# Reordering the last shared-expert down projection, its residual add and the PE warm-up matmuls around the routing tables

A Trainium2 kernel in raw Bass, reviewed for correctness before it was run.

## The reference

~~~python
import numpy as np
import jax
import jax.numpy as jnp
def _softmax(x, axis=-1):
    return jax.nn.softmax(x, axis=axis)
def _gelu(x):
    return jax.nn.gelu(x, approximate=True)
def _silu(x):
    return jax.nn.silu(x)
def _sigmoid(x):
    return jax.nn.sigmoid(x)
def _layernorm(x, axis=-1, eps=1e-05):
    m = jnp.mean(x, axis=axis, keepdims=True)
    v = jnp.var(x, axis=axis, keepdims=True)
    return (x - m) / jnp.sqrt(v + eps)
def _scatter_add(tgt, idx, src, axis=0):
    return tgt.at[idx].add(src)
def _segment_sum(src, seg, n):
    return jax.ops.segment_sum(src, seg, n)
kernel_name = 'mk_seq_preln_d1_jaxref_r8_8492e7'
def setup_inputs(seed: int=0):
    np.random.seed(seed)
    _w = jnp.asarray
    def _L0_attn_setup():
        import jax, jax.numpy as jnp
        import numpy as np
        from jax import lax
        NUM_LEVELS = 2
        NUM_HEADS = 16
        LN_EPS = 1e-05
        ATTN_EPS = 1e-06
        def dwconv(x, filt):
            C = x.shape[-1]
            return lax.conv_general_dilated(x, filt[:, None, :], window_strides=(1,), padding='SAME', dimension_numbers=('NWC', 'WIO', 'NWC'), feature_group_count=C)
        def linear_attention(x, num_heads):
            B, N, C = x.shape
            d = C // num_heads
            h = x.reshape(B, N, num_heads, d)
            q = jax.nn.elu(h) + 1.0
            k = q
            v = h
            kv = jnp.einsum('bnhd,bnhe->bhde', k, v)
            z = k.sum(axis=1)
            num = jnp.einsum('bnhd,bhde->bnhe', q, kv)
            den = jnp.einsum('bnhd,bhd->bnh', q, z)[..., None] + ATTN_EPS
            return (num / den).reshape(B, N, C)
        def layer_norm(x, gamma, beta):
            mu = jnp.mean(x, axis=-1, keepdims=True)
            var = jnp.mean(jnp.square(x - mu), axis=-1, keepdims=True)
            return (x - mu) * lax.rsqrt(var + LN_EPS) * gamma + beta
        key = jax.random.key(seed)
        ks = jax.random.split(key, 7)
        B, S, C, K = (8, 512, 128, 4)
        x = jax.random.normal(ks[0], (B, S, C), dtype=jnp.float32)
        scale = 1.0 / np.sqrt(K)
        h_filter = jax.random.normal(ks[1], (K, C), dtype=jnp.float32) * scale
        g_filter = jax.random.normal(ks[2], (K, C), dtype=jnp.float32) * scale
        h_synth = jax.random.normal(ks[3], (K, C), dtype=jnp.float32) * scale
        g_synth = jax.random.normal(ks[4], (K, C), dtype=jnp.float32) * scale
        norm_gamma = jnp.ones((C,), dtype=jnp.float32)
        norm_beta = jnp.zeros((C,), dtype=jnp.float32)
        return {'x': x, 'h_filter': h_filter, 'g_filter': g_filter, 'h_synth': h_synth, 'g_synth': g_synth, 'norm_gamma': norm_gamma, 'norm_beta': norm_beta}
    _L0_attn_in = _L0_attn_setup()
    def _L0_ffn_setup():
        import jax, jax.numpy as jnp
        import numpy as np
        import math
        E = 16
        TOP_K = 2
        D = 128
        F = 512
        SH = 256
        key = jax.random.key(seed)
        ks = jax.random.split(key, 10)
        s = lambda k, shape, fan: jax.random.normal(k, shape, jnp.float32) / np.sqrt(fan)
        return {'x': jax.random.normal(ks[0], (32, 32, D), jnp.float32), 'gate_w': s(ks[1], (E, D), D), 'up_w': s(ks[2], (E, F, D), D), 'up_b': s(ks[3], (E, F), D), 'gw': s(ks[4], (E, F, D), D), 'gb': s(ks[5], (E, F), D), 'down_w': s(ks[6], (E, D, F), F), 'down_b': s(ks[7], (E, D), F), 'sh_gate_w': s(ks[8], (SH, D), D), 'sh_up_w': s(ks[9], (SH, D), D), 'sh_down_w': s(jax.random.fold_in(key, 11), (D, SH), SH)}
    _L0_ffn_in = _L0_ffn_setup()
    _d = {'L0_attn_x': _L0_attn_in['x'], 'L0_attn_h_filter': _L0_attn_in['h_filter'], 'L0_attn_g_filter': _L0_attn_in['g_filter'], 'L0_attn_h_synth': _L0_attn_in['h_synth'], 'L0_attn_g_synth': _L0_attn_in['g_synth'], 'L0_attn_norm_gamma': _L0_attn_in['norm_gamma'], 'L0_attn_norm_beta': _L0_attn_in['norm_beta'], 'L0_ffn_gate_w': _L0_ffn_in['gate_w'], 'L0_ffn_up_w': _L0_ffn_in['up_w'], 'L0_ffn_up_b': _L0_ffn_in['up_b'], 'L0_ffn_gw': _L0_ffn_in['gw'], 'L0_ffn_gb': _L0_ffn_in['gb'], 'L0_ffn_down_w': _L0_ffn_in['down_w'], 'L0_ffn_down_b': _L0_ffn_in['down_b'], 'L0_ffn_sh_gate_w': _L0_ffn_in['sh_gate_w'], 'L0_ffn_sh_up_w': _L0_ffn_in['sh_up_w'], 'L0_ffn_sh_down_w': _L0_ffn_in['sh_down_w']}
    _x0 = _d['L0_attn_x']
    _d['L0_attn_x'] = jax.random.normal(jax.random.fold_in(jax.random.key(seed), 1), (2, 1024, 128), dtype=_x0.dtype)
    del _x0
    return _d
def reference(L0_attn_x, L0_attn_h_filter, L0_attn_g_filter, L0_attn_h_synth, L0_attn_g_synth, L0_attn_norm_gamma, L0_attn_norm_beta, L0_ffn_gate_w, L0_ffn_up_w, L0_ffn_up_b, L0_ffn_gw, L0_ffn_gb, L0_ffn_down_w, L0_ffn_down_b, L0_ffn_sh_gate_w, L0_ffn_sh_up_w, L0_ffn_sh_down_w):
    def _L0_attn_ref(x, h_filter, g_filter, h_synth, g_synth, norm_gamma, norm_beta):
        import jax, jax.numpy as jnp
        import numpy as np
        from jax import lax
        NUM_LEVELS = 2
        NUM_HEADS = 16
        LN_EPS = 1e-05
        ATTN_EPS = 1e-06
        def dwconv(x, filt):
            C = x.shape[-1]
            return lax.conv_general_dilated(x, filt[:, None, :], window_strides=(1,), padding='SAME', dimension_numbers=('NWC', 'WIO', 'NWC'), feature_group_count=C)
        def linear_attention(x, num_heads):
            B, N, C = x.shape
            d = C // num_heads
            h = x.reshape(B, N, num_heads, d)
            q = jax.nn.elu(h) + 1.0
            k = q
            v = h
            kv = jnp.einsum('bnhd,bnhe->bhde', k, v)
            z = k.sum(axis=1)
            num = jnp.einsum('bnhd,bhde->bnhe', q, kv)
            den = jnp.einsum('bnhd,bhd->bnh', q, z)[..., None] + ATTN_EPS
            return (num / den).reshape(B, N, C)
        def layer_norm(x, gamma, beta):
            mu = jnp.mean(x, axis=-1, keepdims=True)
            var = jnp.mean(jnp.square(x - mu), axis=-1, keepdims=True)
            return (x - mu) * lax.rsqrt(var + LN_EPS) * gamma + beta
        low = x
        highs = []
        lens = []
        for _ in range(NUM_LEVELS):
            lens.append(low.shape[1])
            l = dwconv(low, h_filter)[:, ::2]
            h = dwconv(low, g_filter)[:, ::2]
            highs.append(h)
            low = l
        low = linear_attention(low, NUM_HEADS)
        for h, L in zip(reversed(highs), reversed(lens)):
            up_l = jnp.repeat(low, 2, axis=1)[:, :L]
            up_h = jnp.repeat(h, 2, axis=1)[:, :L]
            low = dwconv(up_l, h_synth) + dwconv(up_h, g_synth)
        return layer_norm(x + low, norm_gamma, norm_beta)
    def _L0_ffn_ref(x, gate_w, up_w, up_b, gw, gb, down_w, down_b, sh_gate_w, sh_up_w, sh_down_w):
        import jax, jax.numpy as jnp
        import numpy as np
        import math
        E = 16
        TOP_K = 2
        D = 128
        F = 512
        SH = 256
        B, S, Dm = x.shape
        h = x.reshape(-1, Dm)
        T = h.shape[0]
        scores = jax.nn.sigmoid(h @ gate_w.T)
        cap = math.ceil(T / E * TOP_K)
        topk_score, topk_ids = jax.lax.top_k(scores.T, cap)
        xin = h[topk_ids]
        up = jnp.einsum('ecd,efd->ecf', xin, up_w) + up_b[:, None, :]
        g = jnp.einsum('ecd,efd->ecf', xin, gw) + gb[:, None, :]
        eo = jax.nn.silu(g) * up
        eo = jnp.einsum('ecf,edf->ecd', eo, down_w) + down_b[:, None, :]
        flat = (eo * topk_score[..., None]).reshape(-1, Dm)
        out = jnp.zeros_like(h).at[topk_ids.reshape(-1)].add(flat)
        out = out.reshape(B, S, Dm)
        shared = jax.nn.silu(jnp.einsum('bsd,fd->bsf', x, sh_gate_w)) * jnp.einsum('bsd,fd->bsf', x, sh_up_w)
        shared = jnp.einsum('bsf,df->bsd', shared, sh_down_w)
        return out + shared
    x = L0_attn_x
    x = x + _L0_attn_ref(_layernorm(x, axis=-1), L0_attn_h_filter, L0_attn_g_filter, L0_attn_h_synth, L0_attn_g_synth, L0_attn_norm_gamma, L0_attn_norm_beta)
    x = x + _L0_ffn_ref(_layernorm(x, axis=-1), L0_ffn_gate_w, L0_ffn_up_w, L0_ffn_up_b, L0_ffn_gw, L0_ffn_gb, L0_ffn_down_w, L0_ffn_down_b, L0_ffn_sh_gate_w, L0_ffn_sh_up_w, L0_ffn_sh_down_w)
    return x
_drawn_inputs = setup_inputs
def setup_inputs(seed=0):
    import zlib
    import numpy as np
    out = dict(_drawn_inputs(seed))
    spreads = {'L0_attn_norm_gamma': (1.0, 0.2), 'L0_attn_norm_beta': (0.0, 0.1)}
    factors = {}
    for name, (base, spread) in spreads.items():
        noise = np.random.default_rng([zlib.crc32(name.encode()), seed]).standard_normal(out[name].shape)
        drawn = base * np.exp(spread * noise) if base else spread * noise
        out[name] = jnp.asarray(drawn.astype(out[name].dtype))
    for name, factor in factors.items():
        out[name] = (out[name] * factor).astype(out[name].dtype)
    return out
~~~

## The kernel before

This version passed the check below.

Parts that the change does not touch are left out, as marked.

~~~python
from contextlib import ExitStack
import concourse.bass as bass
from concourse import mybir
ALU = mybir.AluOpType
ACT = mybir.ActivationFunctionType
AX = mybir.AxisListType
F32 = mybir.dt.float32
F16 = mybir.dt.float16
BF16 = mybir.dt.bfloat16
I32 = mybir.dt.int32
U32 = mybir.dt.uint32
U16 = mybir.dt.uint16
P = 128
LN_EPS = 1e-5
ATTN_EPS = 1e-6
HEAD = 8
def wavelet_attention_moe(nc, x, packed, weights, shared, down_b, out):
    NB, SEQ, C = x.shape
    TOK = NB * SEQ
    E, _, KINDS, FT, _ = weights.shape
    SHT = shared.shape[1] // KINDS
    CAP = -(-TOK * 2 // E)
    BLK = TOK // 256
    BPB = BLK // NB
    NT = TOK // P
    N1, N2 = SEQ // 2, SEQ // 4
    ROW = C + E
    GBUF = 6
    CH = CAP // P
    BITS = 30
    LOW = 14
    HI = 16
    h_rows = nc.dram_tensor("h_rows", [TOK, ROW], F32)
    ctx = ExitStack()
    with ctx:
        ctx.enter_context(nc.allow_low_precision(reason="exact integers"))
        def sb(name, shape, dt=F32):
            return ctx.enter_context(nc.sbuf_tensor(name, shape, dt))
        def sem(name):
            return ctx.enter_context(nc.semaphore(name))
        bank = [ctx.enter_context(nc.psum_tensor(f"bank{i}", [P, 512], F32)) for i in range(8)]
# ... lines 42 to 102 left out
        SGB = 1024 // CAP
        sgate_e = sgate[:, :, :].rearrange("p t n -> p (t n)").rearrange("p (s n) -> p s n", n=CAP)
        UP_BANKS = [bank[i] for i in (0, 1, 2, 6, 7)]
# ... lines 106 to 179 left out
        s_shdn = sem("s_shdn")
        s_shupe = sem("s_shupe")
        s_shsil = sem("s_shsil")
        s_shhid = sem("s_shhid")
# ... lines 184 to 211 left out
        PHASE = ((1, 0), (0, 1), (1, 1), (0, 2))
        TAPS = (((0, 0), (1, 1), (2, 2)), ((3, 1), (4, 2)))
# ... lines 214 to 216 left out
        NORMS = [("x", 0), ("x", 1), ("t", 0), ("t", 1), ("x1", 0), ("t", 2), ("x1", 1), ("t", 3), ("x1", 2), ("x1", 3)]
# ... lines 218 to 222 left out
        LAST = NT // 4 - 1
# ... lines 224 to 229 left out
        ROUNDS = [b for b in range(BITS - LOW - 2, -1, -2)] + [b for b in range(LOW - 2, -1, -2)]
        PERIOD = 5
        block = ctx.enter_context(nc.Block())
        @block.sync
        def _(sp):
            def load_x(b):
                sp.dma_start(x_tok[:, tiles(b), :].rearrange("p (k r) c -> p k (r c)", r=2),
                             x_v[:, b * BPB:(b + 1) * BPB, :]).then_inc(s_x[b], 16)
            load_x(0)
            sp.dma_start(consts[:, :], packed).then_inc(s_const, 16)
            load_x(1)
            sp.dma_start(sh_wT[:, :, :], shared).then_inc(s_shw, 16)
            for e in range(E):
                sp.dma_start(wT[:, e, :, :, :], weights[e]).then_inc(s_wT[e], 16)
            for b in range(NB):
                sp.wait_ge(s_hna, 2 * (b + 1))
                if b == NB - 1:
                    sp.wait_ge(s_hnv, 1)
                sp.wait_ge(s_hrow, 1)
                sp.dma_start(h_v[:, b * BPB:(b + 1) * BPB, :],
                             hrow[:, tiles(b), :].rearrange("p (k r) c -> p k (r c)", r=2)).then_inc(s_hstore, 16)
            sp.dma_start(down_b_bc[:, :, :].rearrange("p e c -> p (e c)"),
                         down_b.rearrange("e c -> (e c)").partition_broadcast(P)).then_inc(s_db_in, 16)
            for n in range(NT // 4):
                sp.wait_ge(s_base, n + 1)
                sp.dma_start(out_v[:, 2 * n:2 * n + 2, :],
                             x1[:, 4 * n:4 * n + 4, :].rearrange("p (k r) c -> p k (r c)", r=2)).then_inc(s_store, 16)
            sp.wait_ge(s_hstore, 16 * NB)
            sp.wait_ge(s_store, 16 * (NT // 4))
            sp.wait_ge(s_scat, 16 * CH * E)
        @block.gpsimd
        def _(pool):
            step = [0]
            def link(ins):
                step[0] += 1
                ins.then_inc(s_pool, 1)
                pool.wait_ge(s_pool, step[0])
            link(pool.memset(ident[:, :], 0.0))
            pool.affine_select(out=ident[:, :], in_=ident[:, :], compare_op=ALU.not_equal, fill=1.0, base=0,
                               pattern=[[-1, P]], channel_multiplier=1).then_inc(s_ident, 1)
            pool.memset(half_pow[:, :], -0.5)
            pool.memset(xp[:, :, :, 0:1], 0.0)
            pool.memset(xp[:, :, :, N1 + 1:N1 + 2], 0.0)
            pool.memset(l1p[:, :, 0:1], 0.0)
            pool.memset(l1p[:, :, N1 + 1:N1 + 4], 0.0)
            for band, n in ((h1p, N1), (r1p, N1), (h2p, N2), (ap_, N2)):
                pool.memset(band[:, :, 0:1], 0.0)
                last = pool.memset(band[:, :, n + 1:n + 2], 0.0)
            last.then_inc(s_pad, 1)
            link(pool.memset(same8[:, :], 1.0))
            link(pool.affine_select(out=same8[:, :], in_=same8[:, :], compare_op=ALU.is_ge, fill=0.0, base=0,
                                    pattern=[[-8, 16], [0, 8]], channel_multiplier=1))
            link(pool.affine_select(out=same8[:, :], in_=same8[:, :], compare_op=ALU.is_ge, fill=0.0, base=7,
                                    pattern=[[8, 16], [0, 8]], channel_multiplier=-1))
            pool.tensor_copy(same8_bf[:, :], same8[:, :])
            pool.affine_select(out=earlier[:, :], in_=same8[:, :], compare_op=ALU.is_ge, fill=0.0, base=-1,
                               pattern=[[1, P]], channel_multiplier=-1)
            link(pool.memset(sel_lo[:, :], 1.0))
            link(pool.affine_select(out=sel_lo[:, :], in_=sel_lo[:, :], compare_op=ALU.is_ge, fill=0.0, base=0,
                                    pattern=[[1, P]], channel_multiplier=-8))
            link(pool.affine_select(out=sel_lo[:, :], in_=sel_lo[:, :], compare_op=ALU.is_ge, fill=0.0, base=7,
                                    pattern=[[-1, P]], channel_multiplier=8))
            pool.iota(token_no[:, :], pattern=[[1, 2], [256, BLK], [0, E]], base=0, channel_multiplier=2,
                      allow_small_or_imprecise_dtypes=True).then_inc(s_masks, 1)
            def norm_scale(n):
                w = norm_tiles_of(n)
                pool.wait_ge(s_stats, n)
                pool.tensor_tensor(rstd[:, w], var_eps[:, w], half_pow[:, w], ALU.pow).then_inc(s_rstd, 1)
            norm_scale(1)
            norm_scale(2)
            pool.wait_ge(s_const, 16)
            pool.wait_ge(s_xp, 4)
            acc, part = h1p[:, 1, 1:N1 + 1], sgate[:, 0, :]
            for k, (r, o) in enumerate(PHASE):
                dst = part if k else acc
                link(pool.tensor_tensor(dst, xp[:, r, 1, o:o + N1], taps[:, 4 + k:5 + k].to_broadcast([P, N1]), ALU.mult))
                if k:
                    ins = pool.tensor_tensor(acc, acc, part, ALU.add)
                    if k < 3:
                        link(ins)
            ins.then_inc(s_h1p, 1)
            pool.wait_ge(s_xnv, NB)
            pool.wait_ge(s_xna, NB)
            pool.tensor_tensor(x_tok[:, :, :], x_tok[:, :, :],
                               beta_bc.unsqueeze(1).to_broadcast([P, NT, C]), ALU.add).then_inc(s_xb, 1)
            for n in range(3, len(NORMS) + 1):
                norm_scale(n)
            def shared_add(n):
                pool.wait_ge(s_shdn, n + 1)
                x1_n = x1[:, group(n), :].rearrange("p i c -> p (i c)")
                pool.tensor_tensor(x1_n, sh_down[:, :], x1_n, ALU.add).then_inc(s_base, 1)
            pool.wait_ge(s_hna, LAST + 1)
            pool.wait_ge(s_hnv, 1)
            for n in range(LAST + 1):
                for t in range(SHT):
                    pool.wait_ge(s_shsil, SHT * n + t + 1)
                    pool.wait_ge(s_shupe, SHT * n + t + 1)
                    if n >= 2:
                        pool.wait_ge(s_shout, n - 1)
                    pool.tensor_tensor(sh_hid[:, n % 2, t, :], sh_up[:, t, :], sgate[:, t, :], ALU.mult).then_inc(s_shhid, 1)
                if n:
                    shared_add(n - 1)
            def gather(e):
                g, k = divmod(e, 8)
                if e % 8 == 0:
                    pool.wait_ge(s_rows, g + 1)
                if e >= GBUF:
                    pool.wait_ge(s_eo, CH * (e - GBUF + 1))
                for c in range(CH):
                    pool.indirect_dma_start(out=gath[:, e % GBUF, c, :], out_offset=None, in_=h_rows[:, :],
                                            in_offset=bass.IndirectOffsetOnAxis(ap=rows[:, g, c, k:k + 1], axis=0),
                                            ).then_inc(s_gath[e % GBUF], 16)
            def scatter(e):
                g, k = divmod(e, 8)
                if e == 0:
                    pool.wait_ge(s_store, 16 * (NT // 4))
                else:
                    pool.wait_ge(s_scat, 16 * CH * e)
                for c in range(CH):
                    pool.wait_ge(s_eo, CH * e + c + 1)
                    pool.indirect_dma_start(out=out_rows, in_=eo[:, e % 2, c, :], in_offset=None,
                                            out_offset=bass.IndirectOffsetOnAxis(ap=rows[:, g, c, k:k + 1], axis=0),
                                            compute_op=ALU.add).then_inc(s_scat, 16)
            pool.wait_ge(s_hstore, 16 * NB)
            for e in range(GBUF - 1):
                gather(e)
                if e == 1:
                    shared_add(LAST)
            for e in range(E):
                if e + GBUF - 1 < E:
                    gather(e + GBUF - 1)
                scatter(e)
        def weigh(act, e):
            act.wait_ge(s_eb, e + 1)
            for c in range(CH):
                act.activation(eo[:, e % 2, c, :], eo[:, e % 2, c, :], ACT.Copy,
                               scale=gath[:, e % GBUF, c, C + e:C + e + 1]).then_inc(s_eo, 1)
        @block.scalar
        def _(act):
            def diagonals(first, scales):
                for k, scale in enumerate(scales):
                    last = act.activation(diag[:, first + k, :], ident[:, :], ACT.Copy, scale=scale)
                last.then_inc(s_diag, 1)
            def norm_tiles(those, dst, src):
                for i in those:
                    last = act.activation(dst(i), src(i), ACT.Identity, bias=shift[:, i:i + 1],
                                          scale=rstd[:, i:i + 1])
                return last
            def norm_x(b):
                act.wait_ge(s_shift, b + 1)
                norm_tiles(range(8 * b + 1, 8 * b + 8, 2), lambda i: xn_tok[:, i, :],
                           lambda i: x_tok[:, i, :]).then_inc(s_xna, 1)
            def keep_xp(b, r):
                act.wait_ge(s_xnT, 2 * b + r + 1)
                act.copy(xp[:, r, b, 1:N1 + 1], bank[2 * b + r][:, :]).then_inc(s_xp, 1)
            act.wait_ge(s_ident, 1)
            act.wait_ge(s_const, 16)
            diagonals(0, [taps[:, 4 + k:5 + k] for k in range(4)])
            norm_x(0)
            act.wait_ge(s_pad, 1)
            keep_xp(0, 0)
            keep_xp(0, 1)
            norm_x(1)
            keep_xp(1, 0)
            keep_xp(1, 1)
            act.wait_ge(s_comb, 1)
            diagonals(9, [tap_sum(1, k) for k in range(5)])
            diagonals(4, [tap_sum(0, k) for k in range(5)])
            act.wait_ge(s_h1, 1)
            act.copy(h1p[:, 0, 1:N1 + 1], bank[4][:, :]).then_inc(s_h1a, 1)
            act.wait_ge(s_l2, 1)
            act.activation(expf[:, :], l2f[:, :], ACT.Exp).then_inc(s_exp, 1)
            act.wait_ge(s_qvT, 1)
            act.copy(vT[:, :], bank[6][:, :]).then_inc(s_vT, 1)
            act.wait_ge(s_qvT, 2)
            act.copy(kT[:, :], bank[7][:, :]).then_inc(s_kT, 1)
            act.wait_ge(s_attnT, 2)
            act.copy(ap_[:, 1, 1:N2 + 1], bank[7][:, 0:N2]).then_inc(s_apa, 1)
            for b in range(NB):
                act.wait_ge(s_up2, b + 1)
                act.copy(r1p[:, b, 2:N1 + 2:2], bank[5 + b][:, 0:N2]).then_inc(s_r1a, 1)
            def normalise_sum(g):
                act.wait_ge(s_shift, norm_no("t", g))
                norm_tiles(range(4 * g, 4 * g + 4), lambda i: x1[:, i, :], psum_t).then_inc(s_aff, 1)
            def features(g):
                act.wait_ge(s_shift, norm_no("x1", g))
                norm_tiles(range(4 * g, 4 * g + (2 if g == LAST else 4)), lambda i: hrow[:, i, 0:C],
                           lambda i: x1[:, i, :]).then_inc(s_hna, 1)
            def keep_hT(g):
                act.wait_ge(s_hTp, g + 1)
                act.copy(hT[:, group(g), :].rearrange("p i t -> p (i t)"), bank[6 + g % 2][:, :]).then_inc(s_hT, 1)
            normalise_sum(0)
            normalise_sum(1)
            for g in range(LAST + 1):
                if g + 2 <= LAST:
                    normalise_sum(g + 2)
                features(g)
                if g:
                    keep_hT(g - 1)
            keep_hT(LAST)
            act.wait_ge(s_logit, 1)
            act.activation(sel[:, 0, :], bank[4][:, 0:256], ACT.Sigmoid).then_inc(s_score, 1)
            act.wait_ge(s_score, 1)
            act.copy(hrow[:, :, C:ROW].rearrange("p (k r) e -> p k r e", r=2),
                     sel[:, 0, :].rearrange("p (r e k) -> p k r e", r=2, e=E)).then_inc(s_hrow, 1)
            def keep_down(n):
                act.wait_ge(s_shout, n + 1)
                if n:
                    act.wait_ge(s_base, n)
                act.copy(sh_down[:, :], bank[4][:, :]).then_inc(s_shdn, 1)
            for n in range(LAST + 1):
                for t in range(SHT):
                    if n:
                        act.wait_ge(s_shhid, SHT * (n - 1) + t + 1)
                    act.wait_ge(s_shg, SHT * n + t + 1)
                    act.activation(sgate[:, t, :], bank[t][:, :], ACT.Silu).then_inc(s_shsil, 1)
                    act.wait_ge(s_shu, SHT * n + t + 1)
                    act.copy(sh_up[:, t, :], bank[2 + t][:, :]).then_inc(s_shupe, 1)
                if n:
                    keep_down(n - 1)
            keep_down(LAST)
            for q in range(E * FT):
                e, j = divmod(q, FT)
                act.wait_ge(s_gu, q + 1)
                if q >= SGB:
                    act.wait_ge(s_hid, q - SGB + 1)
                act.activation(sgate_e[:, q % SGB, :], up_bank(q)[:, CAP:2 * CAP], ACT.Silu,
                               bias=biasT[:, 1, j, e:e + 1]).then_inc(s_sil, 1)
                if j == 2 and e > 0:
                    weigh(act, e - 1)
            weigh(act, E - 1)
        @block.vector
        def _(dve):
            step = [0]
            def link(ins):
                step[0] += 1
                ins.then_inc(s_dve, 1)
                dve.wait_ge(s_dve, step[0])
            def row_stats(n, src):
                w = norm_tiles_of(n)
                for i in range(w.start, w.stop):
                    last = dve.bn_stats(stats[:, i, :], src(i))
                link(last)
                for i in range(w.start, w.stop):
                    last = dve.bn_aggr(mean_var[:, i, :], stats[:, i, :])
                link(last)
                dve.tensor_scalar(var_eps[:, w], mean_var[:, w, 1], LN_EPS, None, ALU.add).then_inc(s_stats, 1)
            def norm_shift(n):
                w = norm_tiles_of(n)
                dve.wait_ge(s_rstd, n)
                dve.scalar_tensor_tensor(shift[:, w], mean_var[:, w, 0], -1.0, rstd[:, w], ALU.mult, ALU.mult).then_inc(s_shift, 1)
            def norm_tiles(those, dst, src):
# ... lines 482 to 573 left out
            norm_shift(norm_no("t", 0))
            for g in range(LAST + 1):
                if g < LAST:
                    stats_of_sum(g + 1)
                block_out(g)
                if g:
                    norm_shift(norm_no("x1", g - 1))
                if g < LAST:
                    norm_shift(norm_no("t", g + 1))
                stats_of_x1(g)
            norm_shift(norm_no("x1", LAST))
            dve.wait_ge(s_shift, len(NORMS))
            norm_tiles(range(4 * LAST + 2, 4 * LAST + 4), lambda i: hrow[:, i, 0:C], x1_t).then_inc(s_hnv, 1)
            dve.wait_ge(s_scT, 1)
            link(dve.tensor_copy(score2[:, :].rearrange("p (t r) -> p r t", r=2),
# ... lines 589 to 705 left out
                if j == 1 and e > 0:
                    add_bias(e - 1)
                if j == 2 and e + 1 < E:
                    keep_x(e + 1)
            add_bias(E - 1)
        @block.tensor
        def _(pe):
            pe.wait_ge(s_ident, 1)
            def stay_warm(n, spare):
                for _ in range(n):
                    pe.matmul(spare[:, 0:P], ident[:, :], ident[:, :], start=True, stop=True)
            stay_warm(18, bank[7])
            for b in range(NB):
                for r in range(2):
                    pe.wait_ge((s_xnv, s_xna)[r], b + 1)
                    for k in range(BPB):
                        last = pe.transpose(bank[2 * b + r][:, k * P:(k + 1) * P], xn_tok[:, 2 * (b * BPB + k) + r, :],
                                            ident[:, :])
                    last.then_inc(s_xnT, 1)
            pe.wait_ge(s_diag, 1)
            pe.wait_ge(s_xp, 2)
            for k, (r, o) in enumerate(PHASE):
                last = pe.matmul(bank[4][:, :], diag[:, k, :], xp[:, r, 0, o:o + N1], start=(k == 0), stop=(k == 3))
            last.then_inc(s_h1, 1)
            def place(n, t):
                blk, par = divmod(4 * n + t, 2)
                return blk // BPB, par, (blk % BPB) * P, bank[n][:, t * P:(t + 1) * P]
            def add_xn(n):
                pe.wait_ge(s_xp, 2 * (n // 2) + 2)
                for t in range(4):
                    b, par, m0, dst = place(n, t)
                    pe.matmul(dst, xp[:, par, b, m0 + 1:m0 + 1 + P], ident[:, :], start=(t == 0), stop=False,
                              skip_group_check=True)
            def synth(n, those, band, d0):
                for t in those:
                    b, par, m0, dst = place(n, t)
                    for k, o in TAPS[par]:
                        last = pe.matmul(dst, band[:, b, m0 + o:m0 + o + P], diag[:, d0 + k, :], start=False,
                                         stop=(d0 == 4 and o == 2), skip_group_check=True)
                return last
            def synth2_high(n, those=range(4)):
                if n // 2 == 0:
                    pe.wait_ge(s_h1a, 1)
                else:
                    pe.wait_ge(s_h1p, 1)
                pe.wait_ge(s_diag, 2)
                synth(n, those, h1p, 9)
            def synth2_low(n):
                pe.wait_ge(s_diag, 3)
                pe.wait_ge(s_r1v, n // 2 + 1)
                pe.wait_ge(s_r1a, n // 2 + 1)
                synth(n, range(4), r1p, 4).then_inc(s_up1, 1)
            add_xn(0)
            add_xn(1)
            synth2_high(0)
            pe.wait_ge(s_l2, 1)
            for k in range(4):
                last = pe.transpose(bank[6][:, k * P:(k + 1) * P], l2f[:, k * P:(k + 1) * P], ident[:, :])
            last.then_inc(s_qvT, 1)
            add_xn(2)
            pe.wait_ge(s_q, 1)
            for k in range(4):
                last = pe.transpose(bank[7][:, k * P:(k + 1) * P], qf[:, k * P:(k + 1) * P], ident[:, :])
            last.then_inc(s_qvT, 1)
            add_xn(3)
            pe.wait_ge(s_vT, 1)
            pe.wait_ge(s_kT, 1)
            for b in range(NB):
                for k in range(2):
                    o = (2 * b + k) * P
                    last = pe.matmul(bank[6][:, b * P:(b + 1) * P], kT[:, o:o + P], vT[:, o:o + P],
                                     start=(k == 0), stop=(k == 1))
            last.then_inc(s_kv, 1)
            synth2_high(1, (0, 1))
            pe.wait_ge(s_kvm, 1)
            for b in range(NB):
                for t in range(2):
                    o = (2 * b + t) * P
                    last = pe.matmul(bank[6 + b][:, t * (C + 16):(t + 1) * (C + 16)], qf[:, o:o + P], kvz[:, b, :],
                                     start=True, stop=True)
            last.then_inc(s_nd, 1)
            pe.wait_ge(s_h2, 1)
            for k, o in TAPS[0]:
                last = pe.matmul(bank[4][:, :], diag[:, 9 + k, :], h2p[:, :, o:o + N2], start=(k == 0), stop=(o == 2))
            last.then_inc(s_up2h, 1)
            for b in range(NB):
                pe.wait_ge(s_attn, b + 1)
                for t in range(2):
                    last = pe.transpose(bank[6 + b][:, t * P:(t + 1) * P], attn_tok[:, b, t, :], ident[:, :])
                last.then_inc(s_attnT, 1)
            def synth1_odd(b, band, d0):
                for k, o in TAPS[1]:
                    last = pe.matmul(bank[5 + b][:, 0:N2], diag[:, d0 + k, :], band[:, b, o:o + N2],
                                     start=(d0 == 9 and k == 3), stop=(d0 == 4 and o == 2), skip_group_check=True)
                return last
            synth1_odd(0, h2p, 9)
            pe.wait_ge(s_diag, 3)
            pe.wait_ge(s_apv, 1)
            synth1_odd(0, ap_, 4).then_inc(s_up2, 1)
            synth1_odd(1, h2p, 9)
            synth2_low(0)
            pe.wait_ge(s_apa, 1)
            synth1_odd(1, ap_, 4).then_inc(s_up2, 1)
            synth2_high(1, (2, 3))
            synth2_low(1)
            for n in (2, 3):
                synth2_high(n)
                synth2_low(n)
            def features_T(n):
                pe.wait_ge(s_hna, n + 1)
                if n == LAST:
                    pe.wait_ge(s_hnv, 1)
                if n >= 2:
                    pe.wait_ge(s_hT, n - 1)
                for t in range(4):
                    last = pe.transpose(bank[6 + n % 2][:, t * P:(t + 1) * P], hrow[:, 4 * n + t, 0:C], ident[:, :])
                last.then_inc(s_hTp, 1)
            def router(n):
                pe.wait_ge(s_hT, n + 1)
                for i in range(4 * n, 4 * n + 4):
                    blk, par = divmod(i, 2)
                    o = par * P + blk
                    last = pe.matmul(bank[4][:, o:par * P + P:BLK], hT[:, i, :], gate_wT, start=True, stop=True)
                return last
            WARM_T = (8, 8, 2, 4)
            WARM_I, WARM_E, WARM_S, WARM_L, WARM_C = 0, 0, 3, 3, 3
            for g in range(LAST + 1):
                pe.wait_ge(s_x1b, g + 1)
                stay_warm(WARM_T[g], bank[5])
                features_T(g)
                if g:
                    router(g - 1)
            last = router(LAST)
            last.then_inc(s_logit, 1)
            stay_warm(WARM_L, bank[6])
            pe.wait_ge(s_score, 1)
            for r in range(2):
                last = pe.transpose(bank[5][:, r * P:(r + 1) * P], sel[:, 0, r * P:(r + 1) * P], ident[:, :])
            last.then_inc(s_scT, 1)
            pe.wait_ge(s_masks, 1)
            def count(n):
                pe.wait_ge(s_cnt, n)
                pe.matmul(bank[5][:, 509:512], same8_bf[:, :], cnt[:, 0:3], start=True, stop=True).then_inc(s_tot, 1)
            def shared_up(n, t, kind):
                if n:
                    pe.wait_ge((s_shsil, s_shupe)[kind], SHT * (n - 1) + t + 1)
                rhs = hT[:, 4 * n:4 * n + 4, :].rearrange("p i t -> p (i t)")
                pe.matmul(bank[2 * kind + t][:, :], sh_wT[:, 2 * kind + t, :], rhs, start=True,
                          stop=True).then_inc((s_shg, s_shu)[kind], 1)
            def shared_down(n, t):
                pe.wait_ge(s_shhid, SHT * (n + 1))
                if n:
                    pe.wait_ge(s_shdn, n)
                for k in range(SHT):
                    last = pe.matmul(bank[4][:, t * P:(t + 1) * P], sh_hid[:, n % 2, k, t * P:(t + 1) * P], sh_wT[:, 4 + k, :],
                                     start=(k == 0), stop=(k == SHT - 1))
                if t == 3:
                    last.then_inc(s_shout, 1)
            stay_warm(WARM_C, bank[6])
            pe.wait_ge(s_shw, 16)
            pe.wait_ge(s_scT, 1)
            for r in range(len(ROUNDS)):
                count(r + 1)
                n, part = divmod(r, PERIOD)
                if n < LAST and part < 4:
                    shared_up(n, part // 2, part % 2)
                    if n:
                        shared_down(n - 1, part)
                else:
                    stay_warm(WARM_S, bank[6])
            pe.wait_ge(s_cnt, len(ROUNDS) + 1)
            pe.matmul(bank[5][:, 510:511], earlier[:, :], cnt[:, 1:2], start=True, stop=True)
            pe.matmul(bank[5][:, 511:512], same8_bf[:, :], cnt[:, 1:2], start=True, stop=False)
            pe.matmul(bank[5][:, 511:512], earlier[:, :], cnt[:, 2:3], start=False, stop=True).then_inc(s_tot, 1)
            pe.wait_ge(s_pos, 1)
            for r in range(2):
                pe.matmul(bank[5][:, r * P:(r + 1) * P], score2[:, r:256:2], ident[:, :], start=True, stop=False)
                last = pe.matmul(bank[5][:, r * P:(r + 1) * P], sel[:, 4, r:256:2], ident[:, :], start=False, stop=True)
            last.then_inc(s_posT, 1)
            for t in range(4):
                shared_down(LAST - 1, t)
                shared_up(LAST, t // 2, t % 2)
            stay_warm(WARM_I, bank[4])
            def table(g):
                pe.wait_ge(s_hot, g + 1)
                for i in range(NT):
                    n = 2 * i + g
                    last = pe.matmul(bank[6 + g][:, 0:P], one_hi[:, n, :, :].rearrange("p a e -> p (a e)"),
                                     one_lo[:, n, :, :].rearrange("p b e -> p (b e)"), start=(i == 0), stop=(i == NT - 1))
                last.then_inc(s_tab, 1)
            def turn_table(g):
                pe.wait_ge(s_itab, g + 1)
                pe.transpose(bank[5][0:HI, 0:P], itab[:, g * HI:(g + 1) * HI], ident[:, :]).then_inc(s_itT, 1)
            def spread(g):
                pe.wait_ge(s_itTe, g + 1)
                pe.matmul(bank[5][:, P:2 * P], sel_lo[:, :], itabT[:, g * P:(g + 1) * P], start=True,
                          stop=True).then_inc(s_spread, 1)
            table(0)
            turn_table(0)
            spread(0)
            for t in range(4):
                shared_down(LAST, t)
            table(1)
            pe.wait_ge(s_rows, 1)
            turn_table(1)
            spread(1)
            def turn_x(e):
                pe.wait_ge(s_gath[e % GBUF], 16 * CH * (e // GBUF + 1))
                if e == 0:
                    pe.wait_ge(s_rows, 2)
                else:
                    pe.wait_ge(s_xs, e)
                for c in range(CH):
                    last = pe.transpose(bank[5][:, c * P:(c + 1) * P], gath[:, e % GBUF, c, 0:C], ident[:, :])
                last.then_inc(s_xsT, 1)
            LAG = 3
            def down(q):
                e, j = divmod(q, FT)
                pe.wait_ge(s_hid, q + 1)
                if q == FT:
                    pe.wait_ge(s_base, NT // 4)
                if j == 0 and e >= 2:
                    pe.wait_ge(s_eb, e - 1)
                for c in range(CH):
                    last = pe.matmul(bank[3 + e % 2][:, c * P:(c + 1) * P], hidden[:, e % 2, j, c * P:(c + 1) * P],
                                     wT[:, e, 2, j, :], start=(j == 0 and c == 0), stop=(j == FT - 1),
                                     skip_group_check=True)
                if j == FT - 1:
                    last.then_inc(s_dn, 1)
            stay_warm(WARM_E, bank[3])
            turn_x(0)
            for q in range(E * FT):
                e, j = divmod(q, FT)
                if j == 0:
                    pe.wait_ge(s_wT[e], 16)
                    pe.wait_ge(s_xs, e + 1)
                if q >= len(UP_BANKS):
                    pe.wait_ge(s_hid, q - len(UP_BANKS) + 1)
                pe.matmul(up_bank(q)[:, 0:CAP], wT[:, e, 0, j, :], xselT[:, e % 2, :], start=True, stop=True)
                pe.matmul(up_bank(q)[:, CAP:2 * CAP], wT[:, e, 1, j, :], xselT[:, e % 2, :], start=True,
                          stop=True).then_inc(s_gu, 1)
                if q >= LAG:
                    down(q - LAG)
                if j == 1 and e + 1 < E:
                    turn_x(e + 1)
            for q in range(E * FT - LAG, E * FT):
                down(q)
_OUTS = [((2, 1024, 128), 'float32')]
def _laid_out(inputs):
    import numpy as np
    v = {k: np.asarray(a) for k, a in inputs.items()}
    attn = lambda n: v["L0_attn_" + n]
    ffn = lambda n: v["L0_ffn_" + n]
    E, F, D = ffn("up_w").shape
    ft, sh = F // 128, ffn("sh_up_w").shape[0] // 128
    bias = [b.reshape(E, ft, 128).transpose(2, 1, 0).reshape(128, ft * E) for b in (ffn("up_b"), ffn("gb"))]
    packed = np.concatenate([attn(n).T for n in ("h_filter", "g_filter", "h_synth", "g_synth")]
                            + [ffn("gate_w").T] + bias
                            + [np.broadcast_to(attn(n), (128, D)) for n in ("norm_gamma", "norm_beta")], axis=1)
    rise = [w.reshape(E, ft, 128, D).transpose(0, 3, 1, 2) for w in (ffn("up_w"), ffn("gw"))]
    fall = ffn("down_w").reshape(E, D, ft, 128).transpose(0, 3, 2, 1)
    weights = np.stack(rise + [fall], axis=2)
    s_rise = [w.reshape(sh, 128, D).transpose(2, 0, 1) for w in (ffn("sh_gate_w"), ffn("sh_up_w"))]
    s_fall = ffn("sh_down_w").reshape(D, sh, 128).transpose(2, 1, 0)
    shared = np.concatenate(s_rise + [s_fall], axis=1)
    return {n: np.ascontiguousarray(a) for n, a in (("x", attn("x")), ("packed", packed), ("weights", weights),
                                                    ("shared", shared), ("down_b", ffn("down_b")))}
def kernel(**inputs):
    import numpy as _np
    import concourse.bacc as _bacc
    from concourse import mybir as _mybir
    from concourse.bass_utils import run_bass_kernel_spmd as _run
    nc = _bacc.Bacc("TRN2", target_bir_lowering=False, num_devices=1)
    arrays, args = {}, []
    for name, a in _laid_out(inputs).items():
        arrays[f"in_{name}_dram"] = a
        args.append(nc.dram_tensor(f"in_{name}_dram", a.shape, _mybir.dt.from_np(a.dtype), kind="ExternalInput").ap())
    for i, (shape, dtype) in enumerate(_OUTS):
        dt = _mybir.dt.from_np(_np.dtype(dtype))
        args.append(nc.dram_tensor(f"out_{i}_dram", shape, dt, kind="ExternalOutput").ap())
    wavelet_attention_moe(nc, *args)
    r = _run(nc, [arrays], core_ids=[0])
    return r.results[0]["out_0_dram"]
~~~

## The change

The change takes the last group's shared-expert down projection off the path between the two routing tables, so that `table(1)`, `turn_table(1)` and `spread(1)` follow `spread(0)` sooner. The projection then runs while the first expert gathers are in flight. Dummy matmuls into `bank[3]` keep the PE clock up where the PE would otherwise wait for row indices and gathers. On Pool, the matching residual add moves behind two more gathers, so that it does not stall descriptor generation while it waits for the later projection.

~~~diff
--- before.py
+++ after.py
@@ -352,9 +352,9 @@
                                             compute_op=ALU.add).then_inc(s_scat, 16)
             pool.wait_ge(s_hstore, 16 * NB)
             for e in range(GBUF - 1):
                 gather(e)
-                if e == 1:
+                if e == 3:
                     shared_add(LAST)
             for e in range(E):
                 if e + GBUF - 1 < E:
                     gather(e + GBUF - 1)
@@ -827,9 +827,10 @@
                     o = par * P + blk
                     last = pe.matmul(bank[4][:, o:par * P + P:BLK], hT[:, i, :], gate_wT, start=True, stop=True)
                 return last
             WARM_T = (8, 8, 2, 4)
-            WARM_I, WARM_E, WARM_S, WARM_L, WARM_C = 0, 0, 3, 3, 3
+            WARM_1 = 8
+            WARM_I, WARM_E, WARM_S, WARM_L, WARM_C = 0, 4, 3, 3, 3
             for g in range(LAST + 1):
                 pe.wait_ge(s_x1b, g + 1)
                 stay_warm(WARM_T[g], bank[5])
                 features_T(g)
@@ -902,11 +903,11 @@
                           stop=True).then_inc(s_spread, 1)
             table(0)
             turn_table(0)
             spread(0)
-            for t in range(4):
-                shared_down(LAST, t)
             table(1)
+            pe.wait_ge(s_shupe, SHT * (LAST + 1))
+            stay_warm(WARM_1, bank[3])
             pe.wait_ge(s_rows, 1)
             turn_table(1)
             spread(1)
             def turn_x(e):
@@ -932,8 +933,10 @@
                                      skip_group_check=True)
                 if j == FT - 1:
                     last.then_inc(s_dn, 1)
             stay_warm(WARM_E, bank[3])
+            for t in range(4):
+                shared_down(LAST, t)
             turn_x(0)
             for q in range(E * FT):
                 e, j = divmod(q, FT)
                 if j == 0:
~~~

## The check

The check is the build for the chip, then a run in the instruction-level simulator with its race detector on. The run must end, and the outputs must be finite and agree with the reference within bounds. The ways it can end:

A. it passes
B. a data race: two accesses to the same memory (SBUF, PSUM or DRAM) that nothing orders, a PSUM bank conflict among them
C. a semaphore race: a wait that different increments can meet, or an increment or clear that is not ordered with a wait and can change what the wait sees
D. deadlock or hang: instructions wait on each other for ever, whether the build finds the cycle, the simulator stops, or the run times out
E. NaN or inf turns up in an output or on the way
F. wrong values: finite, but they differ from the reference by more than the check allows
G. a read of memory that was never written or still holds another tile's data, or an access out of bounds
H. the build refuses the kernel: no space, an operand or instruction that the hardware rules do not allow, or a check of the builder such as low-precision accumulation
I. the chip stops the program with an error

## The review, before the run

Constants: SHT=2, LAST=3, CH=2, FT=4, CAP=256, GBUF=6, NT/4=4, LAG=3.

**bank[3], the new warm-up target.** This is the riskiest place. Its last real writer is `shared_up(3, 1, 1)`, through `bank[2 * kind + t]`. ACT reads it in `act.copy(sh_up[:, t, :], bank[2 + t][:, :]).then_inc(s_shupe, 1)`. That line runs 4×2=8 times, and the t=1 copy of n=3 is the eighth. PE waits `s_shupe` ≥ SHT*(LAST+1) = 8 before `stay_warm(WARM_1, bank[3])`, so the read is over. In the blocks shown only ACT raises `s_shupe`, and it does so in program order. The WARM_E matmuls come later on PE. The next reader follows expert 0's `down`, which PE issues afterwards.

**Stale written-bits in bank[3].** `down` sets start only for j==0 and c==0, so c==1 relies on that start clearing the whole bank. The Trainium skill's PSUM page gives exactly that zero region. The earlier version already did this over 512 columns left by `shared_up`, so 128 warm-up columns add nothing new.

**Can the new wait hang?** ACT's eighth `s_shupe` needs `s_shhid` ≥ 6 (Pool's n=2) and `s_shu` = 8. Pool's n=2 needs `s_shout` ≥ 1. All of these come from PE work placed before `table(0)`, and none needs `shared_down(LAST)`.

**The moved `shared_down(LAST)`.** It waits `s_shhid` ≥ 8. Pool's n=3 products need `s_shsil` and `s_shupe` = 8 and `s_shout` ≥ 2. It also waits `s_shdn` ≥ 3, so `keep_down(2)` has left `bank[4]`. Both can be met.
- ACT's `keep_down(3)` waits `s_shout` = 4 and `s_base` = 3, then enters the expert loop. PE issues the projection before its own expert loop, so there is no cycle.
- Apart from the new `s_shupe` wait, the table chain uses no ACT step. The scalar block is shown whole and touches none of `s_itab`, `s_itTe` or `s_rows`.

**What the old position ordered implicitly.**
- `bank[0]` to `bank[2]` are reused by `up_bank(q)`. Their ACT reads are closed by `s_shhid` ≥ 8, which PE still waits for before q=0.
- `table(1)` writes `bank[7]`. Its last reader, `keep_hT(3)`, is closed by `s_hT` = 4 in `router(LAST)`.
- `sgate_e` aliases `sgate`. ACT overwrites it only after `s_shout` = 4, which follows Pool's last read.

**bank[4] towards expert 1.** `down(4)` keeps `if q == FT: pe.wait_ge(s_base, NT // 4)`. The fourth `s_base` follows `keep_down(3)`, so the ACT read is finished.

**Pool's move.** `range(GBUF - 1)` is 0..4, so `e == 3` is reached exactly once and `s_base` still totals 4. Behind Pool's `s_hstore` wait, gathers 0 to 3 need only `s_rows` ≥ 1 and have no `s_eo` wait. `shared_add(3)` waits `s_shdn` = 4, which needs PE to pass `spread(1)` and hence DVE's group-1 table steps. PE's `turn_x(0)` needs only gather 0, already issued. `turn_x(4)` is issued at q=13, after `down(4)` at q=7, and gather 4 follows the add without depending on that loop. `scatter(0)` still waits for all four stores, and each store waits for its `s_base`.

**bank[5].** `turn_table(1)` is still behind `s_rows` ≥ 1, and `turn_x(0)` behind `s_rows` ≥ 2.

**sh_hid, sh_down, x1.** `sh_hid[:, 1]` is not rewritten after n=3. `sh_down` is not written again after `keep_down(3)`. Group 3 of `x1` has no reader but `shared_add(LAST)` between the `s_hna`/`s_hnv` waits and its store in the code shown.

**Numerics and build.** The arithmetic and operand shapes of the real work are unchanged. The warm-up results are discarded, and `WARM_1` is in scope.

**Least trust.** The omitted DVE code between `score2` and the expert loop deserves the least. If a group-1 table buffer there aliased `sh_hid`, or a wait there relied on `s_shout` or `s_base`, the old order would have hidden it. Nothing shown suggests either.

A 92%, B 3%, C 1%, D 2%, E 0.3%, F 0.8%, G 0.4%, H 0.3%, I 0.2%.

Forecast: A.

## The result

The version passed the check.

## An earlier try

An earlier version of this change failed with a data race:

~~~text
PsumBankConflict: PSUM bank conflict (core 0): PE WRITE(bank3) and the earlier Activation READ(bank3) both use PSUM bank 3, partitions 0-31, and nothing orders them: the earlier instruction is Activation instruction #87 and engine PE is only synchronized with Activation instructions through #83. Two engines may not access one 2048-byte PSUM bank within the same 32-partition quadrant at the same time, reads included and whether or not their bytes overlap (here partitions 0-127 on Activation and 0-127 on PE): the bank is one single-ported RAM per partition and the hardware does not arbitrate. On trn2 the NEFF runs to completion and NRT reports TRAINIUM_NC_ERROR_TYPE_PSUM_COLLISION (NRT_EXEC_COMPLETED_WITH_ERR, code 1004), a colliding read can return corrupted data and a colliding Activation or DVE write is mostly dropped; measured for every pairing of a PE write, an Activation read or write and a DVE read or write in one block, clean across quadrants and across banks. Order the two with a semaphore wait, or put them on different banks. (neuron-cc's scheduler fences such pairs, in a pass concourse does not run; Tile serializes the accesses to each PSUM bank.)
[cut]
~~~

From that version to this one:

~~~diff
--- before.py
+++ after.py
@@ -899,18 +899,19 @@
                 pe.transpose(bank[5][0:HI, 0:P], itab[:, g * HI:(g + 1) * HI], ident[:, :]).then_inc(s_itT, 1)
             def spread(g):
                 pe.wait_ge(s_itTe, g + 1)
                 pe.matmul(bank[5][:, P:2 * P], sel_lo[:, :], itabT[:, g * P:(g + 1) * P], start=True,
                           stop=True).then_inc(s_spread, 1)
             table(0)
             turn_table(0)
             spread(0)
             table(1)
+            pe.wait_ge(s_shupe, SHT * (LAST + 1))
             stay_warm(WARM_1, bank[3])
             pe.wait_ge(s_rows, 1)
             turn_table(1)
             spread(1)
             def turn_x(e):
                 pe.wait_ge(s_gath[e % GBUF], 16 * CH * (e // GBUF + 1))
                 if e == 0:
                     pe.wait_ge(s_rows, 2)
                 else:
~~~

## Which parts matter

Each of these was run through the same check:

- the change without its part at lines 356 to 356 (from `if e == 1:`) of the kernel before: passed the check
- the change without its part at lines 906 to 909 (from `for t in range(4):`) of the kernel before: failed with a data race ("PsumBankConflict: PSUM bank conflict (core 0): PE WRITE(bank4) and the earlier Activation READ(bank4) both use PSUM bank 4, partitions 0-31, and nothing orders them: the earlier instruction is Activation instruction #89 and engine PE is only synchronized with Activation instructions through #88. Two engines may not access one 2048-byte PSUM bank within the same 32-partition quadrant at the same time, reads included and whether or not their bytes overlap (here partitions 0-127 on Activation and 0-127 on PE): the bank is one single-ported RAM per partition")

## Why

Lines 906 to 909 cover the removed `for t in range(4):` loop and the wait and warm-up added behind `table(1)`. Counting ACT's compute calls from the top of the scalar block gives the same instruction numbers the tool prints, and those numbers show what the moved code relied on.

**ACT numbering.** The block reaches 69 at the `hrow[:, :, C:ROW]` copy. The shared-expert loop follows: n=0 is 70 to 73; n=1 is 74 to 77 with `keep_down(0)` as 78; n=2 is 79 to 82 with `keep_down(1)` as 83; n=3 is 84 to 87 with `keep_down(2)` as 88. The last `keep_down(LAST)` is 89.

**bank[3].** ACT #87 is `act.copy(sh_up[:, t, :], bank[2 + t][:, :])` for n=3, t=1, the last ACT read of `bank[3]` before the expert loop. In the kernel before, `shared_down(LAST)` stood ahead of `table(1)` and waited `pe.wait_ge(s_shhid, SHT * (n + 1))`, which is 8. Pool's eighth product needs the eighth `s_shupe`, so PE was ordered behind #87 without naming it.

Moving the projection removed that cover just where new matmuls into `bank[3]` appeared. The earlier try shows the result: PE was synchronized only through #83. That is `keep_down(1)`, the last thing `shared_down(2, t)` had waited for with `pe.wait_ge(s_shdn, n)`.

This version adds `pe.wait_ge(s_shupe, SHT * (LAST + 1))`. The copies run 4 × 2 = 8 times, and the eighth is #87. The same line covers `stay_warm(WARM_E, bank[3])`, which is later in PE order. A threshold of 7 would be met by #85, the copy from `bank[2]`, and would leave the race open (not run).

**The new wait is not a cycle.** PE waits after `table(1)`. The holder, #87, needs the eighth `s_shu`, which `shared_up(3, 1, 1)` gives before `table(0)`. It also needs `s_shhid` ≥ 6, which rests on Pool's n=2 products and on earlier projections. Nothing there needs `shared_down(LAST)`, and the passing run agrees.

**bank[4].** `shared_down(3, t)` waits `s_shdn` ≥ 3, which is #88. It is therefore safe behind `keep_down(2)` but says nothing about #89. The run without lines 906 to 909 keeps the old loop and still has the new one, so the projection is issued twice. The second copy finds both of its waits already met and writes `bank[4]` while #89 may be reading it. The tool names exactly #89, with PE synchronized through #88.

In the passing version the projection appears once. The next writer of `bank[4]`, `down(4)`, waits `pe.wait_ge(s_base, NT // 4)`, which follows #89 through Pool's `shared_add(LAST)`.

**Accumulation.** The warm-up leaves discarded values in 128 columns of `bank[3]`. `down` starts expert 0 with `start=(j == 0 and c == 0)`, which clears the written-bits of the whole bank, so c=1 overwrites its columns.

**Pool's residual add.** The change without the move from `e == 1` to `e == 3` passed. The move is therefore not needed to pass the check. At either place `shared_add(LAST)` runs once and `s_base` reaches 4.

The evidence does not isolate `WARM_E = 4`, and no printed run shows any gain in time. The DVE table code is left out, so its side rests on the passing run.

## On a chip

The pass says nothing about speed. The Trainium skill's TensorE page says the PE clock depends on recent activity in a free-running window of about 3.4 µs, so whether 8 and 4 warm-up matmuls keep it up here would have to be measured on a chip. Had the two accesses of the earlier bank conflict overlapped there, the run would have ended with status 1004, by the tool text.

## The review in hindsight

The review was right. The deciding step was naming the new `bank[3]` warm-up as the riskiest place, finding its last ACT reader as the eighth `s_shupe`, and matching that to the threshold of 8. The earlier try raced on exactly this pair when the wait was missing.

The section on what the old position ordered implicitly asked the question that matters when a waiting block moves, and it closed `bank[0]` to `bank[2]`, `bank[7]` and `sgate`. The `bank[4]` steps also hold: `s_shdn` ≥ 3 covers `keep_down(2)`, and `s_base` covers `keep_down(3)` before expert 1. Its finding that the Pool move is harmless agrees with the run that left the move out. No real flaw stands out.

## What to carry to other kernels

When a block that contains waits is moved later, list every access that the old position ordered through those waits, check which of those that now come earlier are still ordered by some other wait, and give the rest a wait of their own. Dummy matmuls are PSUM writes like any other: before pointing them at a bank, find the last access to that bank, read or write, by each other engine, and check that a wait orders the matmuls behind that very instruction. Moving a block must remove the old copy, because a wait counted for one issue of it does not protect the bank against a second.
